# A change to a kernel

A Trainium2 kernel in raw Bass. Each change is traced through the code before it is run; then its result is given, and at the end why.

## The inputs

From the reference program:

~~~python
kernel_name = 'mk_xattn_ffn_d1_seqx_r4_db7af0'
~~~

The reference program's inputs, by name, type and shape:

~~~text
x: float32 [8, 256, 256]
ctx_1024: float32 [8, 77, 256]
itok_BxS_0_1023: int32 [8, 256]
itok_BxS2_0_2047: int32 [8, 77]
L0_xattn_q1_w: float32 [256, 256]
L0_xattn_q2_w: float32 [256, 256]
L0_xattn_kv1_w: float32 [512, 256]
L0_xattn_kv2_w: float32 [512, 256]
L0_xattn_proj_w: float32 [256, 256]
L0_xattn_proj_b: float32 [256]
L0_xattn_norm_w: float32 [256]
L0_xattn_lambda_1: float32 [1, 16, 1, 1]
L0_xattn_lambda_2: float32 [1, 16, 1, 1]
L0_ffn_gate_w: float32 [8, 256]
L0_ffn_gate_up_proj: float32 [8, 2048, 256]
L0_ffn_down_proj: float32 [8, 256, 1024]
~~~

## The kernel

This version passes the check below. Parts that the changes do not touch are left out, as marked.

~~~python
from contextlib import ExitStack
import numpy as np
import concourse.bass as bass
from concourse import mybir
F32 = mybir.dt.float32
BF16 = mybir.dt.bfloat16
F16 = mybir.dt.float16
I32 = mybir.dt.int32
U32 = mybir.dt.uint32
ALU = mybir.AluOpType
ACT = mybir.ActivationFunctionType
AX = mybir.AxisListType
P = 128
B, S, D = 8, 256, 256
SK = 77
H, HD = 16, 16
E, FF = 8, 1024
T = B * S
TT = T // P
TPB = S // P
KC = D // P
FC = FF // P
CAP = 512
SUB = CAP // P
NS = (2 * T + E * (CAP - 1)) // CAP
NTP = NS * SUB
# ... lines 27 to 31 left out
KW = BG * SK
W1N, W2N = KC * 2 * FF, FC * D
EW = 2 * (W1N + W2N)
# ... lines 35 to 38 left out
ATT = [*range(EARLY * NCH), E * NCH - 2, E * NCH - 1]
LATE = [(n, half * CH // 2) for n in range(EARLY * NCH, E * NCH - 2) for half in range(2)]
LSTG = 4
UNITS = (2, 10, 1, 1, 2, 1)
NU = sum(UNITS)
FILL = [FC * s + c for s, chunks in enumerate(((3, 4, 5, 6), (3,), (1, 3, 5, 6, 7), (1, 3, 5, 6, 7), (1, 2, 3, 5, 6, 7), (1, 2, 3, 5, 6, 7))) for c in chunks]
FILL_HI = [k - 1 if k >= 2 * FC and k % FC == 1 else k for k in FILL]
# ... lines 46 to 51 stand in the diff
        def sb(name, shape, dt):
            return ctx.enter_context(nc.sbuf_tensor(name, shape, dt))
        def sem(name):
            return ctx.enter_context(nc.semaphore(name))
        WE = sb("WE", [P, E, EW], BF16)
        FB = sb("FB", [P, 26624 // 2], BF16)
        identf = sb("identf", [P, P], F32)
        ident = identf[:, :].bitcast(BF16).rearrange("p (n two) -> p n two", two=2)[:, :, 1]
        slot_tok = sb("slot_tok", [P, NTP], I32)
        slot_w = sb("slot_w", [P, NTP], F32)
        slot_at = sb("slot_at", [1, 2 * NS], I32)
        def carver(flat, limit):
            at = [0]
            def take(n, dt=F32, parts=P):
                size = n * (2 if dt in (BF16, F16) else 4) // 2
                size += size % 2
                v = flat[0:parts, at[0]:at[0] + size]
                at[0] += size
                assert at[0] <= limit, (at[0], limit)
# ... lines 71 to 77 left out
        qst = [big(H * S, BF16).rearrange("p (h q) -> p h q", h=H) for _ in range(2)]
        kst = [big(H * 2 * SK, BF16).rearrange("p (h n) -> p h n", h=H) for _ in range(2)]
        VWP = H * VW + 16
        vp = big(B * VWP).rearrange("p (b n) -> p b n", b=B)
        wq_sb = big(KC * 2 * D).rearrange("p (k n) -> p k n", k=KC)
        bias_bc = big(D)
# ... lines 84 to 89 left out
        x2 = big(TPB * D).rearrange("p (t n) -> p t n", t=TPB)
        xmid = big(TPB * D).rearrange("p (t n) -> p t n", t=TPB)
        x2s = big(TPB * 2 * D, BF16).rearrange("p (t s n) -> p t s n", t=TPB, s=2)
        ql = big(4 * S, BF16).rearrange("p (m n) -> p m n", m=4)
        pj_sb = big(KC * D).rearrange("p (k n) -> p k n", k=KC)
        ots = big(4 * 512).rearrange("p (g n) -> p g n", g=4)
        xa = big(TPB * D).rearrange("p (t n) -> p t n", t=TPB)
        xd = big(TPB * D).rearrange("p (t n) -> p t n", t=TPB)
        mT = big(S, BF16)
        o_ab = big(TPB * 2 * D).rearrange("p (t a n) -> p t a n", t=TPB, a=2)
# ... lines 100 to 107 left out
        xn = att(TPB * D).rearrange("p (t n) -> p t n", t=TPB)
        xnT = att(KC * S).rearrange("p (k n) -> p k n", k=KC)
        qh = att(4 * S, BF16).rearrange("p (m n) -> p m n", m=4)
        wk_sb = setup(KC * 2 * D).rearrange("p (k n) -> p k n", k=KC)
        wv_sb = setup(KC * D).rearrange("p (k n) -> p k n", k=KC)
        ctx_sb = setup(KC * B * SK).rearrange("p (k n) -> p k n", k=KC)
        kh = [setup(4 * KW, BF16).rearrange("p (m n) -> p m n", m=4) for _ in range(2)]
        kl = [setup(4 * KW, BF16).rearrange("p (m n) -> p m n", m=4) for _ in range(2)]
        after = carver(tail, 2 * W1N)
        oT, x2T, sq_junk = after(KC * P), after(KC * P), after(D)
        split = [after(2 * CH, BF16).rearrange("p (s n) -> p s n", s=2) for _ in range(2)]
# ... lines 119 to 121 left out
        r_pad = after(NTP)
# ... lines 123 to 132 left out
        here = tables(2 * TT * NTP, F16).rearrange("p (g n j) -> p g n j", n=NTP, j=JL)
        rtab = rt(2 * TT * 3 * NTP, F16).rearrange("p (g k n j) -> p g k n j", k=3, n=NTP, j=JL)
# ... lines 135 to 137 left out
        r_oh = [te(rt(TT * E)) for _ in range(2)]
        r_tot, r_inc, r_slot, r_part = (et(rt(TT * E)) for _ in range(4))
# ... lines 140 to 145 left out
        r_m1, r_m2, r_top, r_diff, r_exp = (sm(TT) for _ in range(5))
# ... lines 147 to 149 left out
        r_tile, r_pos = (sm(2 * TT, F16).rearrange("p (g j) -> p g j", j=JL) for _ in range(2))
        r_sli, r_tilei, r_posi = sm(2 * TT, I32), sm(2 * TT, I32), sm(2 * TT, I32)
        r_nt, r_end, r_start, r_base, r_inv, r_size, r_gap, r_last = (rt(E) for _ in range(8))
        r_sizei = rt(E, I32)
        r_tab = rt(2 * NTP).rearrange("p (k n) -> p k n", k=2)
        r_free = rt(NTP)
        r_exf, r_lenf = rt(NS), rt(NS)
        r_past, r_here, r_left = (rt(NS * E).rearrange("p (i e) -> p i e", e=E) for _ in range(3))
        ffb = carver(FB[:, :], 13312)
        xg = [ffb(2 * D, BF16) for _ in range(2)]
        xgT = [ffb(4 * CAP, BF16).rearrange("p (c n) -> p c n", c=4) for _ in range(2)]
# ... lines 161 to 167 stand in the diff
        stage = [FB[:, 3072 + 2 * CH * n:3072 + 2 * CH * (n + 1)].bitcast(F32) for n in range(STG)]
        logits = FB[:, 7168:7168 + 2 * TT * E].bitcast(F32).rearrange("p (t e) -> p t e", t=TT)
        banks = ctx.enter_context(nc.psum_tensor("bank", [P, 8, 512], F32))
        bank = [banks[:, i, :] for i in range(8)]
        sc_bank, st_bank, v_bank, ot_bank = bank[0:2], bank[2:4], bank[4:6], bank[4]
        k_bank = [bank[0:4], [*bank[4:6], *bank[2:4]]]
        A5, A6, A7 = bank[5], bank[6], bank[7]
        up_bank, turn_bank = [bank[0:2], bank[2:4]], bank[7]
        first_bank = bank[6], bank[7], bank[5], bank[0]
        def turned_bank(n):
            return turn_bank if n < 2 * NS - 1 else bank[0]
        def y_bank(s, kc):
            return bank[4 + (KC * s + kc) % 3]
# ... lines 181 to 183 left out
        xs = nc.dram_tensor("x_parts", [T + SUB * P, 2 * D], BF16, kind="Internal").ap()
# ... lines 185 to 266 left out
        sil_ready = sem("sil_ready")
        h_ready = sem("h_ready")
        hi_ready = sem("hi_ready")
        lo_ready = sem("lo_ready")
        d_mm = sem("d_mm")
# ... lines 272 to 277 stand in the diff
        qst_in = [[sem(f"qst_in{p}{half}") for half in range(2)] for p in range(2)]
        xm_out = [sem(f"xm_out{p}") for p in range(2)]
        x2_out = [sem(f"x2_out{p}") for p in range(2)]
        stage_in = [sem(f"stage_in{p}") for p in range(STG)]
        split_out = sem("split_out")
        parked_in = sem("parked_in")
        late_in = [sem(f"late_in{p}") for p in range(LSTG)]
        late_hi = sem("late_hi")
        neg_ready = sem("neg_ready")
# ... lines 287 to 293 stand in the diff
        PE_PLAN = (
            ("DT", 0, -1), ("S", 2, 0), ("SC", 2, 1), ("S", 3, 0), ("X2", 0, -2), ("SC", 3, 1), ("S", 4, 0), ("S", 5, 0), ("PV", 0, 0),
            ("OT", 0, -1), ("S", 6, 0), ("S", 7, 0), ("SC", 4, 1), ("SC", 5, 1), ("DT", 1, -1), ("PJ", 0, -1), ("SC", 6, 1), ("S", 8, 0),
            ("S", 9, 0), ("SC", 7, 1), ("PV", 1, 0), ("XT", 0, 3), ("LG", 0, -2), ("SC", 8, 1), ("SC", 9, 1), ("X2", 1, -2), ("S", 10, 0),
            ("S", 11, 0), ("SC", 10, 1), ("Q", 0, 3), ("SC", 11, 1), ("OT", 1, -1), ("S", 12, 0), ("PV", 2, 0), ("S", 13, 0), ("PJ", 1, -1),
# ... lines 299 to 329 left out
        def steps(plan, end=None):
            rest = []
            for b in range(B + 3):
                for kind, i, ahead in plan:
                    if FIRST.get(kind, 0) <= b + ahead < B:
                        if end is None or b < B:
# ... lines 336 to 338 left out
            assert end is None or sorted(rest) == sorted(end)
            for kind, n in end or ():
                yield kind, n % TPB, n // TPB
        def keys_written(engine):
            engine.wait_ge(kd_out[0], 16 * 4)
            engine.wait_ge(kd_again, 16 * 2)
            engine.wait_ge(kd_out[1], 16 * 6)
# ... lines 346 to 357 left out
        def parts(n):
            _, o, apart = piece(ATT[n])
# ... lines 360 to 363 left out
        def late_parts(j):
            n, at = LATE[j]
            _, o, apart = piece(n)
            return [WE[:, n // NCH, x + at:x + at + CH // 2] for x in (o, o + apart)]
        def x2T_of(n):
            return oT if n == TT - 1 else x2T
# ... lines 370 to 376 stand in the diff
                if b > 1:
                    sp.wait_ge(xn_ready, 2 * b if b > 2 else 2)
                sp.dma_start(xd if b == 1 else xa, x[b * S:(b + 1) * S, :].rearrange("(t p) n -> p t n", p=P)).then_inc(x1_in if b == 1 else xa_in, 16)
            load_x(0)
            for k in range(KC):
# ... lines 382 to 398 left out
            def load_late(j):
                n, at = LATE[j]
                if j < LSTG:
                    sp.wait_ge(pv_mm, H * B)
                elif j < LSTG + NU:
# ... lines 404 to 406 left out
                if j == NU:
                    sp.wait_ge(xgt_mm, SUB)
                sp.dma_start(late_stage[j % LSTG], piece(n)[0][:, at:at + CH // 2]).then_inc(late_in[j % LSTG], 16)
            def stack_out(dst, r, parts, a, done):
                rows = dst[a, r * HD:(r + 1) * HD].rearrange("d (j half) n -> j d (half n)", half=2)
                src = parts[:, 2 * a:2 * a + 2, :].rearrange("p m n -> p (m n)")
                sp.dma_start(rows, src).then_inc(done, 16)
            def queries_out(b, a):
                if b >= 2:
                    for half in range(2):
                        sp.wait_ge(qst_in[b % 2][half], 32 * (b // 2))
# ... lines 418 to 423 left out
            def keys_in(b, half):
                heads = slice(half * H // 2, (half + 1) * H // 2)
                if b >= 2:
                    sp.wait_ge(st_mm, H * (b - 2) + (half + 1) * H // 2)
                for a in range(2):
                    n = b % BG * SK
                    sp.dma_start(kst[b % 2][64 * a:64 * a + 3 * HD, heads, a * SK:(a + 1) * SK],
                                 kd[b // BG][a, :, heads, n:n + SK]).then_inc(kst_in[b % 2][half], 16)
            def queries_in(b, half):
                heads = slice(half * H // 2, (half + 1) * H // 2)
                sp.wait_ge(qd_out, 96 * (b + 1))
                for a in range(2):
                    sp.dma_start(qst[b % 2][64 * a:64 * a + QROWS, heads, :], qd[b % 2][a, :, heads, :]).then_inc(qst_in[b % 2][half], 16)
# ... lines 437 to 459 left out
            for half in range(2):
                queries_in(0, half)
# ... lines 462 to 472 left out
            for half in range(2):
                keys_in(1, half)
            for n in range(STG, SPLIT_FIRST + STG):
                load_piece(n)
            for half in range(2):
                queries_in(1, half)
            load_x(3)
            sp.wait_ge(zero_ready, 1)
            for i in range(SUB):
# ... lines 482 to 484 left out
            for kind, i, b in steps(SP_PLAN):
# ... lines 486 to 509 left out
                if kind == "W" and piece_of(b, i) is not None and piece_of(b, i) >= SPLIT_FIRST + STG:
                    load_piece(piece_of(b, i))
            for n in range(EARLY * NCH, len(ATT)):
                park_piece(n)
            def turn_tile(s, i):
                c = SUB * s + i
                sp.wait_ge(xg_in[c % 2], 16 * (c // 2))
# ... lines 517 to 522 stand in the diff
                sp.dma_start(WE[:, E - 1, 2 * W1N:EW], wd).then_inc(parked_in, 16)
            due = [FILL[j - NU - LSTG] if j >= NU + LSTG else 0 for j in range(len(LATE))]
            for j in range(LSTG, NU):
                load_late(j)
            for s in range(NS - 1):
                for half in range(2):
                    if s == E - 2 and half == 1:
# ... lines 530 to 535 stand in the diff
        @block.gpsimd
        def _(pool):
            pool_count = [0]
            def step(ins, n=pool_count):
                ins.then_inc(pool_step, 1)
# ... lines 541 to 546 left out
            def lo_part(n, quarter):
# ... lines 548 to 550 left out
                nc.gpsimd.tensor_tensor(lo[:, c], stage[n % STG][:, c], hi[:, c], ALU.subtract).then_inc(w_lo, 1)
            def routing_constants():
# ... lines 553 to 558 left out
                nc.gpsimd.iota(r_pad.rearrange("p (s i) -> p s i", i=SUB), [[0, NS], [P, SUB]], base=T + 1, channel_multiplier=1, allow_small_or_imprecise_dtypes=True).then_inc(rconst_ready, 1)
# ... lines 560 to 566 left out
            def add_epsilon(w, t, src, src_sem, k, mul, eps, done):
                pool.wait_ge(src_sem, k + 1)
                nc.gpsimd.tensor_scalar(veps[:, w, t:t + 1], src, mul, eps, ALU.mult, ALU.add).then_inc(done, 1)
# ... lines 570 to 596 left out
            for kind, i, b in steps(POOL_PLAN):
# ... lines 598 to 600 left out
                if kind == "RM":
                    add_epsilon(2, i, sumsq[:, i:i + 1], ss_ready, TPB * b + i, 1.0 / D, 1e-6, rms_var)
# ... lines 603 to 606 left out
                if kind == "L" and piece_of(b, i // 4) is not None:
# ... lines 608 to 612 left out
            def gather(c):
                if c in (4, 5):
                    pool.wait_ge(xgt_mm, c - 3)
                if c >= 6:
                    pool.wait_ge(xg_turned[c % 2], 16 * (c // 2 - 2))
                pool.indirect_dma_start(out=gathered(c), out_offset=None, in_=xs,
                                        in_offset=bass.IndirectOffsetOnAxis(ap=slot_tok[:, c:c + 1].bitcast(U32), axis=0),
                                        ).then_inc((xg_first if 2 <= c < 4 else xg_in)[c % 2], 16)
# ... lines 621 to 630 stand in the diff
                if s + 1 < NS:
                    gather(SUB * (s + 1) + 2)
                    gather(SUB * (s + 1) + 3)
                if s > 0:
                    scatter(SUB * (s - 1))
                    scatter(SUB * (s - 1) + 1)
                if s + 2 < NS:
                    gather(SUB * (s + 2))
                    gather(SUB * (s + 2) + 1)
                if s > 0:
                    scatter(SUB * (s - 1) + 2)
# ... lines 642 to 649 stand in the diff
                act.wait_ge(stage_in[n % STG], 16 * (n // STG + 1))
                if n == EARLY * NCH:
                    act.wait_ge(v_ready, B)
                    keys_written(act)
                nc.scalar.activation(parts(n)[0], stage[n % STG], ACT.Copy).then_inc(w_hi, 1)
            def xnT_copy(b):
# ... lines 656 to 658 left out
                nc.scalar.activation(xnT.rearrange("p k n -> p (k n)"), A6[:, :], ACT.Copy).then_inc(xnT_ready, 1)
            def q_hi(b, a):
# ... lines 661 to 663 left out
                nc.scalar.activation(qh[:, 2 * a:2 * a + 2, :].rearrange("p m n -> p (m n)"), (A6, A7)[a][:, :], ACT.Copy).then_inc(qh_ready, 1)
            def mt_copy(b):
# ... lines 666 to 668 left out
                nc.scalar.activation(mT[0:64, :], A6[0:64, 0:S // 2].bitcast(BF16), ACT.Copy).then_inc(mT_ready, 1)
# ... lines 670 to 675 left out
            def ots_copy(b, g):
# ... lines 677 to 679 left out
                nc.scalar.activation(ots[:, g, :], ot_bank[:, :], ACT.Copy).then_inc(ots_ready, 1)
# ... lines 681 to 685 left out
            def oT_copy(n):
# ... lines 687 to 689 left out
                nc.scalar.activation(oT, bank[bank_no("OT", n)][:, 0:KC * P], ACT.Copy).then_inc(oT_ready, 1)
            def x2_hi(b, i):
# ... lines 692 to 694 left out
                nc.scalar.activation(x2s[:, i, 0, :], x2[:, i, :], ACT.Copy).then_inc(x2h_ready, 1)
            def x2T_copy(n):
# ... lines 697 to 699 left out
                elif n > 0:
                    act.wait_ge(lg_mm, n)
                nc.scalar.activation(x2T_of(n), bank[bank_no("X2", n)][:, 0:KC * P], ACT.Copy).then_inc(x2T_ready, 1)
            def keys_hi(n, m):
                act.wait_ge(kv_mm, 4 * n + m + 1)
                nc.scalar.activation(kh[n][:, m, :], k_bank[n][m][:, 0:KW], ACT.Copy, scale=SCALE).then_inc(kh_ready, 1)
            def values(b):
# ... lines 707 to 710 left out
                nc.scalar.activation(v, v_bank[b % 2][0:SK, 0:D].rearrange("p (h d) -> p h d", h=H), ACT.Copy).then_inc(v_ready, 1)
# ... lines 712 to 718 left out
            for a in range(2):
                rows = slice(64 * a, 64 * a + 2 * HD), slice(64 * a + 2 * HD, 64 * a + 3 * HD)
                for to, r in zip(rows, (2 * HD, HD)):
                    act.dma_start(kst[0][to, :, a * SK:(a + 1) * SK], kd[0][a, 0:r, :, 0:SK]).then_inc(kst_in[0][0], 16)
# ... lines 723 to 745 left out
            def late_hi_part(j):
                act.wait_ge(late_in[j % LSTG], 16 * (j // LSTG + 1))
                nc.scalar.activation(late_parts(j)[0], late_stage[j % LSTG], ACT.Copy).then_inc(late_hi, 1)
            def difference(j):
                act.wait_ge(diff_mm, j + 1)
                nc.scalar.activation(late_parts(j)[1], bank[(3, 4)[j % 2]][:, :], ACT.Copy).then_inc(diff_ready, 1)
            keys_written(act)
            for kind, i, b in steps(ACT_PLAN, ACT_END):
# ... lines 754 to 772 left out
                if kind == "H" and piece_of(b, i) is not None:
                    hi_part(piece_of(b, i))
            def xgT_copy(i):
                act.wait_ge(xgt_mm, i + 1)
                nc.scalar.activation(xgT[0][:, :, i * P:(i + 1) * P], first_bank[i][:, 0:2 * P].bitcast(BF16).rearrange("p (c n) -> p c n", c=4),
                                     ACT.Copy).then_inc(xgT_by_act, 1)
# ... lines 779 to 790 left out
            nc.scalar.activation(sq_junk[:, 0:1], sq_junk[:, 1:2], ACT.Silu)
            def silu(k):
                act.wait_ge(g_mm, k + 1)
                if k >= 2:
                    act.wait_ge(lo_ready, k - 1)
# ... lines 796 to 809 stand in the diff
                    k = FC * s + c
                    if k > 0:
# ... lines 812 to 818 stand in the diff
            yT_copy(NS - 1, 0)
        @block.vector
        def _(dve):
            count = [0]
            def step(ins):
                count[0] += 1
                ins.then_inc(dve_step, 1)
# ... lines 826 to 835 left out
            def ln1_norm(b):
                for t in range(TPB):
# ... lines 838 to 840 left out
                    nc.vector.tensor_scalar(xn[:, t, :], x_of(b)[:, t, :], mv[:, 0, t, 0:1], rstd[:, 0, t:t + 1],
                                            ALU.subtract, ALU.mult).then_inc(xn_ready, 1)
# ... lines 843 to 848 left out
            def keys_lo(n, m):
                dve.wait_ge(kh_ready, 4 * n + m + 1)
                nc.vector.scalar_tensor_tensor(out=kl[n][:, m, :], in0=k_bank[n][m][:, 0:KW], scalar=SCALE, in1=kh[n][:, m, :],
                                               op0=ALU.mult, op1=ALU.subtract).then_inc(kl_ready, 1)
# ... lines 853 to 862 left out
            def q_lo(b, a):
                dve.wait_ge(qh_ready, 2 * b + a + 1)
                m = slice(2 * a, 2 * a + 2)
                nc.vector.tensor_tensor(ql[:, m, :].rearrange("p m n -> p (m n)"), (A6, A7)[a][:, :], qh[:, m, :].rearrange("p m n -> p (m n)"),
                                        ALU.subtract).then_inc(ql_ready, 1)
# ... lines 868 to 873 left out
            def negate(b):
# ... lines 875 to 879 left out
                step(nc.vector.tensor_scalar(hi, src, -1.0, None, ALU.mult))
                nc.vector.scalar_tensor_tensor(out=lo, in0=src, scalar=-1.0, in1=hi,
                                               op0=ALU.mult, op1=ALU.subtract).then_inc(mneg_ready, 1)
# ... lines 883 to 899 left out
            for k in range(KC):
                nc.vector.tensor_scalar(pj_sb[:, k, :], pj_sb[:, k, :], normw[:, k:k + 1], None, ALU.mult).then_inc(pj_ready, 1)
# ... lines 902 to 905 left out
            for kind, i, b in steps(DVE_PLAN, DVE_END):
# ... lines 907 to 917 left out
                if kind == "DV":
                    if n == 0:
                        dve.wait_ge(pads_out, 32 * SUB)
# ... lines 921 to 929 left out
                    nc.vector.tensor_tensor(o_sb[:, i, :], o_ab[:, i, 0, :], o_ab[:, i, 1, :], ALU.add).then_inc(o_ready, 1)
                if kind == "P1":
# ... lines 932 to 936 left out
                    nc.vector.scalar_tensor_tensor(out=xmid[:, i, :], in0=bank[bank_no("PJ", n)][:, 0:D], scalar=rstd[:, 2, i:i + 1], in1=xd[:, i, :],
                                                   op0=ALU.mult, op1=ALU.add).then_inc(xm1_ready, 1)
                if kind == "P2":
                    dve.wait_ge(xm1_ready, n + 1)
                    nc.vector.tensor_tensor(xmid[:, i, :], xmid[:, i, :], bias_bc, ALU.add).then_inc(xm_ready, 1)
# ... lines 942 to 944 left out
                if kind == "N2":
# ... lines 946 to 949 left out
                    nc.vector.tensor_scalar(x2[:, i, :], xmid[:, i, :], mv[:, 1, i, 0:1], rstd[:, 1, i:i + 1],
                                            ALU.subtract, ALU.mult).then_inc(x2_ready, 1)
                if kind == "XL":
                    dve.wait_ge(x2h_ready, n + 1)
                    nc.vector.tensor_tensor(x2s[:, i, 1, :], x2[:, i, :], x2s[:, i, 0, :], ALU.subtract).then_inc(x2l_ready, 1)
                if kind == "LC":
                    if n == TT - 5:
                        keys_written(dve)
                        dve.wait_ge(v_ready, B)
                        nc.vector.tensor_scalar(nident, identf[:, :], -1.0, None, ALU.mult).then_inc(neg_ready, 1)
# ... lines 960 to 971 left out
            for c, m in ((0, r_m1), (1, r_m2)):
                step(nc.vector.tensor_reduce(m, prev, AX.X, ALU.max))
                if c == 1:
                    nc.vector.tensor_tensor(r_diff, r_m2, r_m1, ALU.subtract).then_inc(route_d, 1)
# ... lines 976 to 982 left out
            nc.vector.tensor_tensor(r_mask.rearrange("p e t -> p t e"), r_oh[0], r_oh[1], ALU.add).then_inc(route_m, 1)
# ... lines 984 to 1000 left out
            step(nc.vector.tensor_scalar(r_fits, r_fits, float(NS - E), None, ALU.is_le))
            step(nc.vector.tensor_tensor(r_extra, r_extra, bc(r_fits, E), ALU.mult))
            step(nc.vector.tensor_reduce(r_nt, r_extra.rearrange("p j e -> p e j"), AX.X, ALU.max))
            step(nc.vector.tensor_scalar(r_nt, r_nt, 1.0, None, ALU.add))
            step(nc.vector.tensor_tensor_scan(r_end, r_one8, r_nt, 0.0, ALU.mult, ALU.add))
            step(nc.vector.reciprocal(r_inv, r_nt))
            step(nc.vector.tensor_tensor(r_inv, r_inc[:, :, TT - 1], r_inv, ALU.mult))
            step(nc.vector.tensor_scalar(r_sizei, r_inv, 1.0, float(CAP), ALU.add, ALU.min))
            step(nc.vector.tensor_copy(r_size, r_sizei))
            step(nc.vector.reciprocal(r_inv, r_size))
            step(nc.vector.tensor_tensor(r_start, r_end, r_nt, ALU.subtract))
            step(nc.vector.tensor_scalar(r_base, r_start, float(CAP), None, ALU.mult))
            step(nc.vector.tensor_scalar(r_gap, r_size, -1.0, float(CAP), ALU.mult, ALU.add))
            step(nc.vector.scalar_tensor_tensor(out=r_part, in0=r_slot, scalar=0.25, in1=bc(r_inv, TT), op0=ALU.add, op1=ALU.mult))
            step(nc.vector.tensor_scalar(r_parti, r_part, -0.5, None, ALU.add))
            step(nc.vector.tensor_tensor(r_part, r_parti, bc(r_gap, TT), ALU.mult))
            step(nc.vector.tensor_tensor(r_slot, r_slot, bc(r_base, TT), ALU.add))
            step(nc.vector.tensor_tensor(r_slot, r_slot, r_part, ALU.add))
            for c in range(2):
                step(nc.vector.tensor_tensor(r_key, r_oh[c], r_slot.rearrange("p e t -> p t e"), ALU.mult))
                step(nc.vector.tensor_reduce(r_sl[:, c * TT:(c + 1) * TT], r_key, AX.X, ALU.add))
# ... lines 1022 to 1028 left out
            for q in range(RG):
# ... lines 1030 to 1033 left out
                step(nc.vector.tensor_tensor(here[:, g], r_cols[:, 0:NTP, :].unsqueeze(1).broadcast_to([P, G, NTP, JL]), spread(r_tile, NTP), ALU.is_equal))
                nc.vector.tensor_tensor(oneh[:, g], r_cols.unsqueeze(1).broadcast_to([P, G, P, JL]), spread(r_pos, P), ALU.is_equal).then_inc(route_t, 1)
                nc.vector.tensor_tensor(rtab[:, g, 0], here[:, g], spread(r_toks, NTP), ALU.mult).then_inc(route_t, 1)
            dve.wait_ge(route_mm, 2)
            toks = bank[2][:, 0:NTP]
            step(nc.vector.scalar_tensor_tensor(out=r_free, in0=toks, scalar=0.0, in1=r_pad, op0=ALU.is_equal, op1=ALU.mult))
            nc.vector.scalar_tensor_tensor(out=slot_tok[:, :], in0=toks, scalar=-1.0, in1=r_free, op0=ALU.add, op1=ALU.add).then_inc(idx_ready, 1)
            for q in range(RG):
                g = slice(q * G, (q + 1) * G)
                for k, v in ((1, halves(r_wh)), (2, halves(r_wl))):
                    nc.vector.tensor_tensor(rtab[:, g, k], here[:, g], spread(v, NTP), ALU.mult).then_inc(route_w, 1)
            every = lambda v: v.unsqueeze(1).broadcast_to([P, NS, E])
            slot_no = bc(r_iota[:, 0:NS], E)
            step(nc.vector.tensor_tensor(r_past, slot_no, every(r_end), ALU.is_ge))
            step(nc.vector.tensor_reduce(r_exf, r_past, AX.X, ALU.add))
            step(nc.vector.tensor_scalar(slot_at[:, 0:NS], r_exf[0:1, :], float(E - 1), float(EW), ALU.min, ALU.mult))
            step(nc.vector.tensor_tensor(r_here, slot_no, every(r_start), ALU.is_ge))
            step(nc.vector.tensor_tensor(r_here, r_here, r_past, ALU.subtract))
            step(nc.vector.tensor_tensor(r_last, r_start, r_size, ALU.mult))
            step(nc.vector.tensor_tensor(r_last, r_last, r_inc[:, :, TT - 1], ALU.add))
            step(nc.vector.tensor_tensor(r_left, slot_no, every(r_size), ALU.mult))
            step(nc.vector.tensor_tensor(r_left, every(r_last), r_left, ALU.subtract))
            step(nc.vector.tensor_tensor(r_left, r_left, every(r_size), ALU.min))
            step(nc.vector.tensor_tensor(r_left, r_left, r_here, ALU.mult))
            step(nc.vector.tensor_reduce(r_lenf, r_left, AX.X, ALU.add))
            nc.vector.tensor_scalar(slot_at[:, NS:2 * NS], r_lenf[0:1, :], 1.0, float(CAP), ALU.max, ALU.min).then_inc(slots_ready, 1)
            dve.wait_ge(route_mm, 3)
            step(nc.vector.tensor_copy(r_tab.rearrange("p k n -> p (k n)"), bank[1][:, 0:2 * NTP]))
            nc.vector.tensor_tensor(slot_w[:, :], r_tab[:, 0, :], r_tab[:, 1, :], ALU.add).then_inc(w_ready, 1)
            for i in (1, 3):
                dve.wait_ge(xgt_mm, i + 1)
                nc.vector.tensor_copy(xgT[0][:, :, i * P:(i + 1) * P],
                                      first_bank[i][:, 0:2 * P].bitcast(BF16).rearrange("p (c n) -> p c n", c=4)).then_inc(xgT_by_dve, 1)
            def hidden(k):
                dve.wait_ge(sil_ready, k + 1)
# ... lines 1069 to 1088 stand in the diff
                dve.wait_ge(late_hi, j + 1)
                hi, lo = late_parts(j)
                nc.vector.tensor_tensor(lo, late_stage[j % LSTG], hi, ALU.subtract).then_inc(late_lo, 1)
            for s in range(NS):
                for c in range(FC):
                    k = FC * s + c
# ... lines 1095 to 1103 stand in the diff
                    if s == NS - 1 and c == 4:
                        result(SUB * (s - 1) + 1)
                    if k in FILL:
                        late_lo_part(NU + FILL.index(k))
            hidden_lo(FC * NS - 1)
            yT_copy(NS - 1)
            for c in range(LAST, NTP):
                result(c)
        @block.tensor
        def _(pe):
# ... lines 1114 to 1120 left out
            def transposed_x(b):
                pe.wait_ge(xn_ready, TPB * (b + 1))
                A = bank_for(6, xnT_ready, b + 1)
                for k in range(KC):
                    for t in range(TPB):
                        ins = nc.tensor.transpose(A[:, k * S + t * P:k * S + (t + 1) * P], xn[:, t, k * P:(k + 1) * P], identf[:, :])
                ins.then_inc(xt_mm, 1)
            def queries(b, a):
                pe.wait_ge(wq_in, 16 * KC)
                pe.wait_ge(xnT_ready, b + 1)
                A = bank_for(6 + a, ql_ready, 2 * b + a + 1)
                for half in range(2):
                    m = 2 * a + half
                    for k in range(KC):
                        ins = nc.tensor.matmul(A[:, half * S:(half + 1) * S], wq_sb[:, k, m * P:(m + 1) * P], xnT[:, k, :],
                                               start=(k == 0), stop=(k == KC - 1))
                ins.then_inc(q_mm, 1)
            def scores_for_max(b, g):
# ... lines 1139 to 1148 left out
                for n, h in enumerate(heads):
                    ins = nc.tensor.matmul(sc_bank[g % 2][:, 2 * SK * n:2 * SK * (n + 1)], qst[b % 2][:, h, t * P:(t + 1) * P], kst[b % 2][:, h, :],
                                           start=True, stop=True)
                ins.then_inc(sc_mm, 1)
            def transposed_max(b):
                pe.wait_ge(mneg_ready, b + 1)
                A = bank_for(6, mT_ready, b + 1)
                for t in range(TPB):
                    ins = nc.tensor.transpose(A[0:64, t * 64:(t + 1) * 64].bitcast(BF16), mneg[:, t].rearrange("p a s h -> p (a s h)"), ident[:, :])
                ins.then_inc(mt_mm, 1)
            def scores(b, h):
# ... lines 1160 to 1165 left out
                for a in range(2):
                    ins = nc.tensor.matmul(st_bank[h % 2][0:SK, a * S:(a + 1) * S], kst[b % 2][:, h, a * SK:(a + 1) * SK], qst[b % 2][:, h, :],
                                           start=True, stop=True)
                ins.then_inc(st_mm, 1)
# ... lines 1170 to 1181 left out
            def heads_to_tokens(n, i):
                pe.wait_ge(ots_ready, 4 * (n // TPB) + 4)
                for a in range(2):
                    A = bank_for((2 if n == TT - 1 else 5) + a, o_ready, n + 1)
                    for g in range(4):
                        c = a * S + i * P
                        ins = nc.tensor.transpose(A[:, g * P:(g + 1) * P], ots[:, g, c:c + P], identf[:, :])
                ins.then_inc(dt_mm, 1)
            def turned(src, src_sem, n, done, bank_no, taken_by):
                pe.wait_ge(src_sem, n + 1)
                A = bank_for(bank_no, taken_by, n + 1)
                for k in range(KC):
                    ins = nc.tensor.transpose(A[:, k * P:(k + 1) * P], src[:, k * P:(k + 1) * P], identf[:, :])
                ins.then_inc(done, 1)
            def product(src, src_sem, n, weights, width, done, bank_no, taken_by):
                pe.wait_ge(src_sem, n + 1)
                A = bank_for(bank_no, taken_by, n + 1)
                for k in range(KC):
                    ins = nc.tensor.matmul(A[:, 0:width], src[:, k * P:(k + 1) * P], weights[:, k, :], start=(k == 0), stop=(k == KC - 1))
                ins.then_inc(done, 1)
# ... lines 1202 to 1205 left out
            def keys(n):
                for m in range(4):
                    if n == 1 and m >= 2:
                        pe.wait_ge(kl_ready, m + 1)
                    for k in range(KC):
                        ins = nc.tensor.matmul(k_bank[n][m][:, 0:KW], wk_sb[:, k, m * P:(m + 1) * P], ctx_sb[:, k, n * KW:(n + 1) * KW],
                                               start=(k == 0), stop=(k == KC - 1))
                    ins.then_inc(kv_mm, 1)
            def values(b):
# ... lines 1215 to 1220 left out
                for k in range(KC):
                    ins = nc.tensor.matmul(v_bank[b % 2][0:SK, 0:D], ctx_sb[:, k, b * SK:(b + 1) * SK], wv_sb[:, k, :],
                                           start=(k == 0), stop=(k == KC - 1))
                ins.then_inc(v_mm, 1)
# ... lines 1225 to 1262 left out
            def differences(n):
                for j in range(unit[0], unit[0] + n):
# ... lines 1265 to 1272 left out
                    to = bank[(3, 4)[j % 2]][:, :]
                    nc.tensor.matmul(to, identf[:, :], late_stage[j % LSTG], start=True, stop=False)
                    nc.tensor.matmul(to, nident, late_parts(j)[0], start=False, stop=True).then_inc(diff_mm, 1)
# ... lines 1276 to 1308 left out
            for j in range(2 * TT):
# ... lines 1310 to 1314 left out
                ins = nc.tensor.matmul(bank[2][:, 0:NTP], oneh[:, g, :, o], rtab[:, g, 0, :, o], start=(j == 0), stop=(j == 2 * TT - 1))
            ins.then_inc(route_mm, 1)
            differences(UNITS[3])
            for j in range(2 * TT):
# ... lines 1319 to 1321 left out
                ins = nc.tensor.matmul(bank[1][:, 0:2 * NTP], oneh[:, g, :, o], rtab[:, g, 1:3, :, o].rearrange("p k n -> p (k n)"),
                                       start=(j == 0), stop=(j == 2 * TT - 1))
            ins.then_inc(route_mm, 1)
            wf = WE[:, :, :].rearrange("p e n -> p (e n)")
            long = [nc.tensor.shape_register(n) for n in range(2)]
            def turned_rows(i):
                pe.wait_ge((xg_in if i < 2 else xg_first)[i % 2], 16)
                A = first_bank[i][:, 0:2 * P].bitcast(BF16)
                for c in range(4):
                    ins = nc.tensor.transpose(A[:, c * P:(c + 1) * P], gathered(i)[:, c * P:(c + 1) * P], ident[:, :])
                ins.then_inc(xgt_mm, 1)
            clamped = "the vector engine bounds the table by min and max before it stores it"
            def slot_table():
                _, v = nc.values_load_multi_w_load_instructions(slot_at[0:1, :], engines=[pe.engine], min_val=0, max_val=(E - 1) * EW,
                                                                skip_runtime_bounds_check_because=clamped)
                return v[0:NS], [nc.s_assert_within(n, 1, CAP, skip_runtime_bounds_check_because=clamped) for n in v[NS:2 * NS]]
            def set_length(s):
                pe.move_shape([long[s % 2]], [[(1, length[s])]])
            def up(s, c, at):
                k = FC * s + c
# ... lines 1342 to 1356 left out
                terms = [(kc, wpart, part) for kc in range(KC) for wpart, part in ((0, 0), (0, 1), (1, 0))]
                for gu in range(2):
                    to = up_bank[k % 2][gu][:, :].shape_from_register(long[s % 2])
                    for z, (kc, wpart, part) in enumerate(terms):
                        o = wpart * W1N + kc * 2 * FF + gu * FF + c * P
                        ins = nc.tensor.matmul(to, wf[:, bass.ds(at + o, P)], xgT[s % 2][:, 2 * part + kc, :].shape_from_register(long[s % 2]),
                                               start=(z == 0), stop=(z == len(terms) - 1))
                ins.then_inc(g_mm, 1)
            def down(s, c, at):
                k = FC * s + c
                pe.wait_ge(lo_ready, k + 1)
                for kc in range(KC):
                    before = KC * s + kc - 3
                    if c == 0 and before >= 0:
                        pe.wait_ge(yT_ready[before % KC], before // KC + 1)
                    to = y_bank(s, kc)[:, :].shape_from_register(long[s % 2])
                    for wpart, part in ((0, 0), (0, 1), (1, 0)):
# ... lines 1374 to 1380 stand in the diff
                for kc in range(KC):
                    pe.wait_ge(yT_ready[kc], s + 1)
                if 0 < 2 * s + half < 2 * NS - 1:
                    pe.wait_ge(y_ready, 2 * (2 * s + half))
                for i in range(2):
                    r = (2 * half + i) * P
                    for kc in range(KC):
                        ins = nc.tensor.transpose(turned_bank(2 * s + half)[:, i * D + kc * P:i * D + (kc + 1) * P], yT[:, kc, r:r + P], identf[:, :])
                ins.then_inc(yt_mm, 1)
# ... lines 1390 to 1395 left out
            at, length = slot_table()
# ... lines 1397 to 1399 left out
            pe.wait_ge(w_lo, 4 * EARLY * NCH)
            for s in range(NS):
                for c in range(FC):
                    up(s, c, at[s])
                    if c >= 2:
# ... lines 1405 to 1413 stand in the diff
            down(NS - 1, FC - 2, at[NS - 1])
            down(NS - 1, FC - 1, at[NS - 1])
            turned_result(NS - 1, 0)
            turned_result(NS - 1, 1)
_SHAPES = {"x": (T, D), "ctxT": (D, B * SK), "wqT": (D, 2 * D), "wkT": (D, 2 * D), "wvT": (D, D), "projT": (D, D),
           "proj_b": (D,), "norm_w": (D, 1), "lam1": (H,), "lam2": (H,), "gateT": (D, E), "w1": (E, P, W1N), "w2": (E, P, W2N)}
def kernel(**inputs):
# ... lines 1421 to 1425 left out
    def by_half(w1, w2):
        return np.stack([w1, w2]).reshape(2, H // 2, 2, HD, D).transpose(4, 0, 2, 1, 3).reshape(D, 2 * D)
    arrays = {
        "x": a["x"].reshape(T, D),
        "ctxT": a["ctx_1024"].reshape(B * SK, D).T,
        "wqT": by_half(a["L0_xattn_q1_w"], a["L0_xattn_q2_w"]),
        "wkT": by_half(kv1[:D], kv2[:D]),
        "wvT": kv1[D:].T,
        "projT": a["L0_xattn_proj_w"].T,
        "proj_b": a["L0_xattn_proj_b"],
        "norm_w": a["L0_xattn_norm_w"].reshape(D, 1),
# ... lines 1437 to 1440 left out
        "w2": a["L0_ffn_down_proj"].transpose(0, 2, 1).reshape(E, FC, P, D).transpose(0, 2, 1, 3).reshape(E, P, W2N),
# ... lines 1442 to 1444 left out
    out = nc.dram_tensor("out", (T + SUB * P, D), F32, kind="ExternalOutput").ap()
    moe_attention_kernel(nc, *args, out)
    r = _run(nc, [{k: cont(v) for k, v in arrays.items()}], core_ids=[0])
    return r.results[0]["out"][:T].reshape(B, S, D)
~~~

## The check

Each version is built for the chip and then run in the instruction-level simulator with its race detector on. The run must end, and the outputs must be finite and agree with the reference within bounds. A version can fail by a data race, a semaphore race, a deadlock, NaN or inf, wrong values, a read of memory that it has not written, or a refusal by the build. The simulator fills memory that was never written with NaN and refuses most reads of bytes that still belong to an earlier tile.

## Change 1, to the kernel above

~~~diff
--- before.py
+++ after.py
@@ -46,6 +46,7 @@
 JL = 4
 LAST = NTP - SUB
 RG = 4
+BY_DMA = range(6, NS - 2)
 def moe_attention_kernel(nc, x, ctxT, wqT, wkT, wvT, projT, proj_b, norm_w, lam1, lam2, gateT, w1, w2, out):
     ctx = ExitStack()
     with ctx:
@@ -161,7 +162,8 @@
         hid = [ffb(CAP) for _ in range(2)]
         hT = [ffb(2 * CAP, BF16).rearrange("p (s n) -> p s n", s=2) for _ in range(3)]
         yT = ffb(KC * CAP).rearrange("p (k n) -> p k n", k=KC)
-        y_sb = [ffb(D) for _ in range(2)]
+        y_parts = yT.rearrange("p k n -> p (k n)").bitcast(BF16).rearrange("p (i k f) -> p i k f", i=SUB, k=2 * KC)
+        y_sb = [ffb(D) for _ in range(2)] + [hT[2].rearrange("p s n -> p (s n)")[:, 2 * D * i:2 * D * (i + 1)].bitcast(F32) for i in range(2)]
         spare = carver(FB[:, 7680:13312], 5632)
         pr = [tail[:, 2 * W1N + 1024 * n:2 * W1N + 1024 * (n + 1)].bitcast(F32) for n in range(4)] + [spare(512) for _ in range(4)]
         late_stage = [tail[:, 2 * W1N + CH * n:2 * W1N + CH * (n + 1)].bitcast(F32) for n in range(LSTG)]
@@ -272,6 +274,9 @@
         yT_ready = [sem(f"yT{kc}_ready") for kc in range(KC)]
         yt_mm = sem("yt_mm")
         y_ready = sem("y_ready")
+        yh_ready = sem("yh_ready")
+        y_turned = [sem(f"y_turned{i}") for i in range(SUB)]
+        yw_ready = sem("yw_ready")
         dve_step = sem("dve_step")
         pool_step = sem("pool_step")
         kst_in = [[sem(f"kst_in{p}{half}") for half in range(2)] for p in range(2)]
@@ -287,7 +292,7 @@
         diff_mm = sem("diff_mm")
         diff_ready = sem("diff_ready")
         late_lo = sem("late_lo")
-        y_out = [sem(f"y_out{p}") for p in range(2)]
+        y_out = [sem(f"y_out{i}") for i in range(SUB)]
         xg_in = [sem(f"xg_in{p}") for p in range(2)]
         xg_first = [sem(f"xg_first{p}") for p in range(2)]
         block = ctx.enter_context(nc.Block())
@@ -370,7 +375,23 @@
         def gathered(c):
             return y_sb[c % 2].bitcast(BF16) if 2 <= c < 4 else xg[c % 2]
         def result_tile(c):
-            return xg[c % 2].bitcast(F32) if LAST <= c < LAST + 2 else y_sb[c % 2]
+            return xg[c % 2].bitcast(F32) if LAST <= c < LAST + 2 else y_sb[c % (SUB if c >= SUB * BY_DMA[0] else 2)]
+        def result_tile_free(engine, c):
+            before = c - (SUB if c >= SUB * BY_DMA[0] + 2 else 2)
+            if before >= 0:
+                engine.wait_ge(y_out[before % SUB], 16 * (before // SUB + 1))
+        def h_buffer(k):
+            return k % 3 if k < FC * BY_DMA[0] else k % 2
+        def h_before(k):
+            return next((j for j in range(k - 1, -1, -1) if h_buffer(j) == h_buffer(k)), None)
+        def turned_by_pe(s):
+            return 2 * (s - sum(n < s for n in BY_DMA))
+        def y_parts_free(engine, s):
+            if s - 1 in BY_DMA:
+                for i in range(SUB):
+                    engine.wait_ge(y_turned[i], 16 * (BY_DMA.index(s - 1) + 1))
+            elif s > 0:
+                engine.wait_ge(yt_mm, turned_by_pe(s))
         @block.sync
         def _(sp):
             def load_x(b):
@@ -517,6 +538,12 @@
                 if s >= 2:
                     sp.wait_ge(g_mm, FC * (s - 1))
                 sp.dma_start(xgT[s % 2][:, :, i * P:(i + 1) * P], xg[c % 2].rearrange("p (k f) -> p k f", k=4), transpose=True).then_inc(xg_turned[c % 2], 16)
+            def turn_result(s, i):
+                c = SUB * s + i
+                for kc in range(KC):
+                    sp.wait_ge(yT_ready[kc], s + 1)
+                result_tile_free(sp, c)
+                sp.dma_start(y_sb[i].bitcast(BF16).rearrange("p (k f) -> p k f", k=2 * KC), y_parts[:, i], transpose=True).then_inc(y_turned[i], 16)
             def park_in():
                 sp.wait_ge(split_out, 64)
                 sp.wait_ge(late_lo, len(LATE) - NU)
@@ -530,6 +557,9 @@
                         park_in()
                     for i in range(2):
                         turn_tile(s + 1, 2 * half + i)
+                    if s - 1 in BY_DMA:
+                        for i in range(2):
+                            turn_result(s - 1, 2 * half + i)
                     for j in range(NU, len(LATE)):
                         if FC * s + (0, 3)[half] <= due[j] < FC * s + (3, FC)[half]:
                             load_late(j)
@@ -621,10 +651,10 @@
             def scatter(c):
                 pool.wait_ge(y_ready, c + 1)
                 if c >= SUB and c % SUB == 0:
-                    for p in range(2):
-                        pool.wait_ge(y_out[p], 8 * c)
+                    for i in range(SUB):
+                        pool.wait_ge(y_out[i], 16 * (c // SUB))
                 pool.indirect_dma_start(out=out, out_offset=bass.IndirectOffsetOnAxis(ap=slot_tok[:, c:c + 1].bitcast(U32), axis=0),
-                                        in_=result_tile(c), in_offset=None, compute_op=ALU.add).then_inc(y_out[c % 2], 16)
+                                        in_=result_tile(c), in_offset=None, compute_op=ALU.add).then_inc(y_out[c % SUB], 16)
             for c in range(SUB + 2):
                 gather(c)
             for s in range(NS):
@@ -642,8 +672,8 @@
                     scatter(SUB * (s - 1) + 3)
             for i in range(SUB):
                 scatter(SUB * (NS - 1) + i)
-            for p in range(2):
-                pool.wait_ge(y_out[p], 8 * NTP)
+            for i in range(SUB):
+                pool.wait_ge(y_out[i], 16 * NS)
         @block.scalar
         def _(act):
             def hi_part(n):
@@ -796,14 +826,22 @@
                 nc.scalar.activation(hid[k % 2], up_bank[k % 2][0][:, :], ACT.Silu).then_inc(sil_ready, 1)
             def hidden_hi(k):
                 act.wait_ge(h_ready, k + 1)
-                if k >= 3:
-                    act.wait_ge(d_mm, k - 2)
-                nc.scalar.activation(hT[k % 3][:, 0, :], hid[k % 2], ACT.Copy).then_inc(hi_ready, 1)
+                if h_before(k) is not None:
+                    act.wait_ge(d_mm, h_before(k) + 1)
+                nc.scalar.activation(hT[h_buffer(k)][:, 0, :], hid[k % 2], ACT.Copy).then_inc(hi_ready, 1)
             def yT_copy(s, kc):
                 act.wait_ge(d_mm, FC * (s + 1))
-                if s > 0:
-                    act.wait_ge(yt_mm, 2 * s)
+                y_parts_free(act, s)
                 nc.scalar.activation(yT[:, kc, :], y_bank(s, kc)[:, :], ACT.Copy).then_inc(yT_ready[kc], 1)
+            def result_hi(s, kc):
+                act.wait_ge(d_mm, FC * (s + 1))
+                y_parts_free(act, s)
+                nc.scalar.activation(y_parts[:, :, kc, :], y_bank(s, kc).rearrange("p (i f) -> p i f", i=SUB), ACT.Copy).then_inc(yh_ready, 1)
+            def weighted_hi(c):
+                act.wait_ge(y_turned[c % SUB], 16 * (BY_DMA.index(c // SUB) + 1))
+                act.wait_ge(y_ready, c)
+                nc.scalar.activation(turn_bank[:, c % 2 * D:(c % 2 + 1) * D], y_sb[c % SUB].bitcast(BF16)[:, 0:D], ACT.Copy,
+                                     scale=slot_w[:, c:c + 1]).then_inc(yw_ready, 1)
             act.wait_ge(idx_ready, 1)
             for s in range(NS):
                 for c in range(FC):
@@ -812,7 +850,14 @@
                         hidden_hi(k - 1)
                     silu(k)
                     if c in (1, 2) and s > 0:
-                        yT_copy(s - 1, c - 1)
+                        if s - 1 in BY_DMA:
+                            result_hi(s - 1, c - 1)
+                        else:
+                            yT_copy(s - 1, c - 1)
+                    if c in (5, 6, 7) and s - 1 in BY_DMA:
+                        weighted_hi(SUB * (s - 1) + c - 5)
+                    if c == 0 and s - 2 in BY_DMA:
+                        weighted_hi(SUB * (s - 1) - 1)
                     if k in FILL_HI:
                         late_hi_part(NU + FILL_HI.index(k))
             hidden_hi(FC * NS - 1)
@@ -1069,20 +1114,25 @@
                 nc.vector.tensor_tensor(hid[k % 2], hid[k % 2], up_bank[k % 2][1][:, :], ALU.mult).then_inc(h_ready, 1)
             def hidden_lo(k):
                 dve.wait_ge(hi_ready, k + 1)
-                nc.vector.tensor_tensor(hT[k % 3][:, 1, :], hid[k % 2], hT[k % 3][:, 0, :], ALU.subtract).then_inc(lo_ready, 1)
+                nc.vector.tensor_tensor(hT[h_buffer(k)][:, 1, :], hid[k % 2], hT[h_buffer(k)][:, 0, :], ALU.subtract).then_inc(lo_ready, 1)
             def yT_copy(s):
                 dve.wait_ge(d_mm, FC * (s + 1))
-                if s > 0:
-                    dve.wait_ge(yt_mm, 2 * s)
+                y_parts_free(dve, s)
                 nc.vector.tensor_copy(yT[:, 1, :], y_bank(s, 1)[:, :]).then_inc(yT_ready[1], 1)
+            def result_lo(s, kc):
+                dve.wait_ge(yh_ready, KC * BY_DMA.index(s) + kc + 1)
+                nc.vector.tensor_tensor(y_parts[:, :, KC + kc, :], y_bank(s, kc).rearrange("p (i f) -> p i f", i=SUB), y_parts[:, :, kc, :], ALU.subtract).then_inc(yT_ready[kc], 1)
             def result(c):
-                dve.wait_ge(yt_mm, c // 2 + 1)
+                if c // SUB in BY_DMA:
+                    dve.wait_ge(yw_ready, c - SUB * BY_DMA[0] + 1)
+                    nc.vector.scalar_tensor_tensor(out=y_sb[c % SUB], in0=y_sb[c % SUB].bitcast(BF16)[:, D:2 * D], scalar=slot_w[:, c:c + 1],
+                                                   in1=turn_bank[:, c % 2 * D:(c % 2 + 1) * D], op0=ALU.mult, op1=ALU.add).then_inc(y_ready, 1)
+                    return
+                dve.wait_ge(yt_mm, turned_by_pe(c // SUB) + c % SUB // 2 + 1)
                 if LAST <= c < LAST + 2:
                     dve.wait_ge(xg_turned[c % 2], 32 * (NS - 1))
-                elif c >= LAST + 2:
-                    dve.wait_ge(y_out[c % 2], 16 * (c // 2 - 1))
-                elif c >= 2:
-                    dve.wait_ge(y_out[c % 2], 16 * (c // 2))
+                else:
+                    result_tile_free(dve, c)
                 turned = turned_bank(c // 2)[:, c % 2 * D:(c % 2 + 1) * D]
                 nc.vector.tensor_scalar(result_tile(c), turned, slot_w[:, c:c + 1], None, ALU.mult).then_inc(y_ready, 1)
             def late_lo_part(j):
@@ -1095,9 +1145,17 @@
                     if k > 0:
                         hidden_lo(k - 1)
                     hidden(k)
-                    if c in (4, 5, 7) and 0 < s < NS - 1:
+                    if s - 1 in BY_DMA:
+                        if c in (2, 3):
+                            result_lo(s - 1, c - 2)
+                        if c in (6, 7):
+                            result(SUB * (s - 1) + c - 6)
+                    elif c in (4, 5, 7) and 0 < s < NS - 1:
                         result(SUB * (s - 1) + (4, 5, 7).index(c))
-                    if c == 0 and s > 1:
+                    if s - 2 in BY_DMA:
+                        if c < 2:
+                            result(SUB * (s - 2) + 2 + c)
+                    elif c == 0 and s > 1:
                         result(SUB * (s - 1) - 1)
                     if s == NS - 1 and c in (4, 6, 7):
                         result(SUB * (s - 1) + (4, 0, 6, 7).index(c))
@@ -1374,7 +1432,7 @@
                         o = 2 * W1N + wpart * W2N + c * D + kc * P
                         first = c == 0 and wpart == 0 and part == 0
                         last = c == FC - 1 and wpart == 1
-                        ins = nc.tensor.matmul(to, wf[:, bass.ds(at + o, P)], hT[k % 3][:, part, :].shape_from_register(long[s % 2]),
+                        ins = nc.tensor.matmul(to, wf[:, bass.ds(at + o, P)], hT[h_buffer(k)][:, part, :].shape_from_register(long[s % 2]),
                                                start=first, stop=last, skip_group_check=True)
                 ins.then_inc(d_mm, 1)
             def turned_result(s, half):
@@ -1405,9 +1463,9 @@
                         down(s, c - 2, at[s])
                     elif s > 0:
                         down(s - 1, FC - 2 + c, at[s - 1])
-                    if c == 3 and s > 0:
+                    if c == 3 and s > 0 and s - 1 not in BY_DMA:
                         turned_result(s - 1, 0)
-                    if c == (6 if s < NS - 1 else 5) and s > 0:
+                    if c == (6 if s < NS - 1 else 5) and s > 0 and s - 1 not in BY_DMA:
                         turned_result(s - 1, 1)
                     if c == 3 and s + 1 < NS:
                         set_length(s + 1)
~~~

### Trace

1. Hunks in order.
- `BY_DMA = range(6, NS - 2)`.
- `y_parts` views `yT` as bf16. `y_sb` gains two tiles carved from `hT[2]`.
- New semaphores `yh_ready`, `y_turned[4]`, `yw_ready`; `y_out` goes from 2 to 4.
- Helpers: `result_tile`, `result_tile_free`, `h_buffer`, `h_before`, `turned_by_pe`, `y_parts_free`.
- SP: `turn_result`, called after `turn_tile`.
- Pool: `y_out` waits and increments by `c % SUB`.
- ACT: `hidden_hi` buffer and wait, `result_hi`, and `weighted_hi` writing bank 7.
- DVE: `hidden_lo`, `result_lo`, new `result` branch and schedule.
- PE: `down` uses `h_buffer`; `turned_result` is skipped for DMA slots.

2. Sizes. NS = (4096 + 4088)//512 = 15, NTP = 60, LAST = 56, and BY_DMA is 6..12. FB holds xg 1024, xgT 4096, hid 2048, hT 3072, yT 2048 and y_sb 1024, together 13312 bf16 elements. That meets the limit exactly, and the new tiles allocate nothing. `hT[2]` has 1024 bf16 elements, so each new tile is 512 bf16 = 256 fp32 = D. `y_parts` is 2048 = 4·4·128.

3. Is `hT[2]` dead before tile 2 or 3 is written? `h_buffer(k)` gives 47→2, 48→0, 49→1, 50→0, and no later k gives 2. The first writer is `turn_result(6, 2)`, which waits `yT_ready[kc]` at 7. Those increments follow `result_hi(6, ·)` behind `d_mm` 56, and `down` k=47 is increment 48. The reader is finished.

4. Two-buffer hidden state. `h_before(48)=45`, `h_before(49)=46`, `h_before(50)=48`; `hidden_hi(50)` waits `d_mm` 49. PE issues `up(50)` and then `down(48)`, and `hidden_hi(50)` needs only these, not `up(51)`. No cycle arises. At c = 0 and 1 the previous slot's downs 6 and 7 keep the same distance.

5. Result tiles. c=24 waits for 22 and c=25 for 23 (both under the old `c % 2` map); 26 and 27 also wait for 22 and 23, harmlessly; 28 waits for 24 in `y_sb[0]`. Slot 13 (52..55) waits for 48..51. c=56 and 57 use `xg` behind `xg_turned` 448 = 28·16. c=58 waits for 54, the same `y_sb[2]`. Early, c=5 waits `y_out[3]` at 16, which is scatter 3. Each `y_out[i]` receives 15 increments of 16, matching the final `16 * NS`; the `c % SUB == 0` wait leaves one in flight per semaphore.

6. PE turn counts. `turned_by_pe` is 12 at s=6, 12 at 13 and 14 at 14. `result(52)` waits `yt_mm` 13, and `yT_copy(14)` waits 14 after both halves of slot 13. `yT_copy(13)` waits for all `y_turned` at 112 = 7·16. `result_hi(6)` waits `yt_mm` 12, after `turned_result(5, 1)`. These agree.

7. Can two incrementers of `yT_ready` cross? ACT increments for slot 5, DVE for slot 6. `result_lo(6, kc)` waits `yh_ready`, set by an ACT instruction behind `yT_copy(5, kc)` on ACT's strict FIFO. Returning, ACT's slot 13 copy waits for DMAs issued only after `yT_ready` reached 13. The increments stay ordered.

8. PSUM. `result_lo(s, 0)` reads `y_bank(s, 0)` after ACT's read signalled, while ACT may read `y_bank(s, 1)`, another bank. `down(s+1)` kc=1 takes the `(s, 0)` bank only after `yT_ready[0] >= s+1`; kc=0 takes the third bank after `(s-1, 1)`. Since `yT_ready` now follows both readers, reuse is covered.

9. Bank 7 is shared by halves, so disjoint columns would still collide. `weighted_hi(c)` waits `y_ready >= c`, hence DVE has finished reading c-1; DVE reads c only after `yw_ready`. First, c=24 needs `result(23)`, issued at s=7, c=0. When PE returns, `turned_result(13, 0)` waits `y_ready` 52, and `result(51)` is issued at s=14, c=1, before PE's c=3 turn. Every pair of accesses is separated.

10. Order on ACT and DVE at s=7. ACT issues weighted 24, 25, 26 at c=5, 6, 7 and 27 at s=8, c=0. DVE issues results 24, 25 at c=6, 7 and 26, 27 at s=8, c=0, 1. `weighted_hi(26)` needs `result(25)`, behind `hidden_lo` of c=6 and `hidden` of c=7; ACT issues their `hidden_hi` and `silu` before `weighted_hi(26)`. At s=8, c=0 the same holds for 27 and result 26. At s=14, DVE gives 50, 51, then 52, 53 at c=4, 54, 55 at c=6, 7: none missing or doubled.

11. SP and Pool. SP iteration 8 begins with `turn_tile(9, 0)`, needing `gather(36)` from Pool iteration 7, behind scatters 24 and 25. Their results need `turn_result(6, 0/1)` in SP iteration 7, half 0, already issued. Half 1 of SP 8 needs `gather(38)`, behind scatters 26 and 27, whose results occur at s=8, c=0 and 1 using SP 7's second half. `turn_result(7, ·)` waits `yT_ready` 8, produced at DVE s=8, c=2 and 3, whose ups need only slot 8 tiles turned in SP 7. The last call is slot 12 at SP iteration 13, within `range(NS - 1)`. No cycle is found.

12. Transpose values. `y_parts[d, i, kc, f]` holds feature kc·128+d for token f; blockwise transpose yields token, kc, d. Thus bytes 0..511 are hi and 512..1023 lo. The existing `turn_tile` uses the same [128, 4, 128] bf16 form. Both sides of the new call are contiguous, and the builder's treatment of that is not shown. All transposes remain on SP, one stream; the Trainium skill's DMA page identifies corruption between different transposing streams, absent here.

13. In-place result. Output element j occupies bytes 4j..4j+3 and input j is at 512+2j. A write would damage a later input only if 4j+3 ≥ 512+2(j+1), so j ≥ 256; the last j is 255. Could a two-port mode break ascending order? There are two tensor inputs, one in PSUM, and fp32 output. The Trainium skill's VectorE page limits two-port modes to single-source SBUF operations. The hi half, overwritten first, was already read by ACT before `yw_ready`.

14. Operand rules and values. ACT writes fp32 to PSUM; DVE has one PSUM input each time; the pointer scalar is fp32. `slot_w` is written by DVE before its result loop, and the `y_ready` wait follows those results. hi·w + lo·w keeps about sixteen bits. Columns beyond `length` carry old bank data as in the full-width `yT_copy`; their initial contents rest on left-out lines. `yh_ready` is 2·index+kc+1, matching ACT order.

15. No fault follows from the printed lines. The riskiest access is `weighted_hi` on bank 7, closed by `act.wait_ge(y_ready, c)`; next is the overlapping in-place `result`, closed by its byte positions. Residual doubt lies in builder handling of the contiguous transpose and overlap. The forecast is that the version should pass.

Verdict before the run: it passes the check (chance of passing: 80 in 100).

### Result

The version passed the check. It also gave the right result on a Trainium2 chip.

## Why change 1 passed

A near version failed with a semaphore race:

~~~text
SemaphoreRace: DVE (I-5404) waits for semaphore $225 y_out0 >= 400, which can be met by Pool (I-1738) (incremented it to 400) and also by Pool (I-1746) (incremented it to 416): on hardware the wait may pass after either.
~~~

From that version to this one (the hunks that bear on the fault; 2 others are left out):

~~~diff
--- before.py
+++ after.py
@@ -293,5 +293,5 @@
         diff_ready = sem("diff_ready")
         late_lo = sem("late_lo")
-        y_out = [sem(f"y_out{p}") for p in range(2)]
+        y_out = [sem(f"y_out{i}") for i in range(SUB)]
         xg_in = [sem(f"xg_in{p}") for p in range(2)]
         xg_first = [sem(f"xg_first{p}") for p in range(2)]
@@ -377,4 +377,8 @@
         def result_tile(c):
             return xg[c % 2].bitcast(F32) if LAST <= c < LAST + 2 else y_sb[c % (SUB if c >= SUB * BY_DMA[0] else 2)]
+        def result_tile_free(engine, c):
+            before = c - (SUB if c >= SUB * BY_DMA[0] + 2 else 2)
+            if before >= 0:
+                engine.wait_ge(y_out[before % SUB], 16 * (before // SUB + 1))
         def h_buffer(k):
             return k % 3 if k < FC * BY_DMA[0] else k % 2
@@ -539,5 +543,5 @@
                 for kc in range(KC):
                     sp.wait_ge(yT_ready[kc], s + 1)
-                sp.wait_ge(y_out[c % 2], 16 * (c // 2 - (s > BY_DMA[0])))
+                result_tile_free(sp, c)
                 sp.dma_start(y_sb[i].bitcast(BF16).rearrange("p (k f) -> p k f", k=2 * KC), y_parts[:, i], transpose=True).then_inc(y_turned[i], 16)
             def park_in():
@@ -648,8 +652,8 @@
                 pool.wait_ge(y_ready, c + 1)
                 if c >= SUB and c % SUB == 0:
-                    for p in range(2):
-                        pool.wait_ge(y_out[p], 8 * c)
+                    for i in range(SUB):
+                        pool.wait_ge(y_out[i], 16 * (c // SUB))
                 pool.indirect_dma_start(out=out, out_offset=bass.IndirectOffsetOnAxis(ap=slot_tok[:, c:c + 1].bitcast(U32), axis=0),
-                                        in_=result_tile(c), in_offset=None, compute_op=ALU.add).then_inc(y_out[c % 2], 16)
+                                        in_=result_tile(c), in_offset=None, compute_op=ALU.add).then_inc(y_out[c % SUB], 16)
             for c in range(SUB + 2):
                 gather(c)
@@ -1129,8 +1132,6 @@
                 if LAST <= c < LAST + 2:
                     dve.wait_ge(xg_turned[c % 2], 32 * (NS - 1))
-                elif c >= LAST + 2:
-                    dve.wait_ge(y_out[c % 2], 16 * (c // 2 - 1))
-                elif c >= 2:
-                    dve.wait_ge(y_out[c % 2], 16 * (c // 2 - (c // SUB > BY_DMA[0])))
+                else:
+                    result_tile_free(dve, c)
                 turned = turned_bank(c // 2)[:, c % 2 * D:(c % 2 + 1) * D]
                 nc.vector.tensor_scalar(result_tile(c), turned, slot_w[:, c:c + 1], None, ALU.mult).then_inc(y_ready, 1)
~~~

The easiest place to break is result-tile reuse once the distance grows from two tiles to four. The message puts `y_out0 >= 400` on DVE. By the near version's `16 * (c // 2 - (c // SUB > BY_DMA[0]))` that is c = 52: 16 · (26 − 1) = 400. With two semaphores, scatter 48 is the 25th even scatter (400) and scatter 50 the 26th (416).

`scatter` waits for earlier completions only when `c % SUB == 0`, so 48 and 50 can be in flight together. DMA increments from the two can mix, and a count of 400 does not prove that 48 has finished reading `y_sb[0]`. The Trainium skill's DMA page says so of two in-flight DMAs sharing a semaphore; the message names the same two-increment ambiguity.

Here `then_inc(y_out[c % SUB], 16)` sends 48 to `y_out[0]` and 50 to `y_out[2]`. `result_tile_free(dve, 52)` waits for `y_out[0]` at 16 · 13 = 208. The next increment there is scatter 52, which needs `y_ready` 53 and so follows that wait. Before scatter 52, Pool also waits for 208 on all four.

The kernel before the change also had two semaphores, but its ordinary wait reached back two tiles. The next same-parity increment was then c's own scatter, behind that wait.

The trace in hindsight. The forecast was right. Step 5 decided it: it paired each tile with the scatter that frees it and noted that the `c % SUB == 0` wait "leaves one in flight per semaphore". It did not name the next increment after each wait; for c = 52 that is scatter 52 itself. Steps 3, 6, 9 and 13 also recount: last `hT[2]` use k = 47, 112 = 7 · 16, `y_ready` 52, and no input overrun below j = 256. Step 12 left the builder's treatment of the contiguous transpose open, step 15 that of the in-place overlap too, and step 14 the initial contents past `length`. The simulator pass and the stated correct chip result settle these for the inputs that were run.

To carry over. When a change lengthens the reuse distance of buffers freed by DMAs on a shared counting semaphore, list which later DMA can increment it before the wait passes without being ordered after the increments that the wait counts. Keeping at most one unconfirmed DMA per semaphore, as the four `y_out` do here, is enough to rule that out.
